# A change to a kernel

A Trainium2 kernel in Tile. Each change is traced through the code before it is run; then its result is given, and at the end why.

## The inputs

From the reference program:

~~~python
kernel_name = 'mk_adaln_d2_jaxref_r8_28c836'
~~~

The reference program's inputs, by name, type and shape:

~~~text
L0_attn_x: float32 [8, 256, 128]
L0_attn_w_qkv: float32 [384, 128]
L0_attn_w_gated: float32 [128, 128]
L0_attn_w_proj: float32 [128, 128]
L0_attn_gn_weight: float32 [128]
L0_attn_gn_bias: float32 [128]
L0_ffn_Wg: float32 [128, 8]
L0_ffn_W1: float32 [8, 128, 512]
L0_ffn_b1: float32 [8, 512]
L0_ffn_W2: float32 [8, 512, 128]
L0_ffn_b2: float32 [8, 128]
L0_c: float32 [8, 128]
L0_wmod: float32 [128, 768]
L1_attn_Wq: float32 [128, 128]
L1_attn_Wk: float32 [128, 128]
L1_attn_Wv: float32 [128, 128]
L1_attn_Wo: float32 [128, 128]
L1_ffn_router_w: float32 [8, 128]
L1_ffn_router_b: float32 [8]
L1_ffn_gate_w: float32 [8, 512, 128]
L1_ffn_up_w: float32 [8, 512, 128]
L1_ffn_down_w: float32 [8, 128, 512]
L1_c: float32 [8, 128]
L1_wmod: float32 [128, 768]
~~~

## The kernel

This version passes the check below. Parts that the changes do not touch are left out, as marked.

~~~python
from contextlib import ExitStack
import numpy as np
import concourse.bass as bass
import concourse.tile as tile
from concourse import mybir
from concourse.masks import make_causal_mask, make_identity
from concourse._compat import with_exitstack
FP = mybir.dt.float32
BF = mybir.dt.bfloat16
I32 = mybir.dt.int32
U32 = mybir.dt.uint32
AF = mybir.ActivationFunctionType
ALU = mybir.AluOpType
AX = mybir.AxisListType
P = 128
B, T, C = 8, 256, 128
NH, HD = 16, 8
NE, FF = 8, 512
NFC = FF // P
G = 4
GT = B * T // G
# ... lines 22 to 28 stand in the diff
EPS = 1e-5
SA, CA, SB, CB = range(4)
MOD_ORDER = (0, 1, 3, 4, 2, 5)
PACE = {
    "a0.kt": 3, "a0.rstd": 3, "a0.xn": 2, "a1.hT": 2, "a1.k": 2, "a1.q": 3, "a1.rstd": 2,
    "a1.stats": 0, "a1.turn": 2, "a1.xn": 0, "att.sums": 2, "att.weights": 0, "blanks": 2,
    "c0.begin": 2, "c0.gw": 3, "c1.begin": 8, "c1.gather": 2, "c1.out": 3, "c1.scale": 2,
    "cl.begin": 4, "cl.pp": 0, "e1.behind": 2, "head10": 0, "head13": 2, "head3": 0, "head9": 0,
    "mod.rows": 2, "n.pp": 0, "n.q": 2, "n.rstd": 2, "op.first": 4, "op.max": 3, "op.place": 0,
    "op.project": 0, "r0.count": 0, "r0.hot": 0, "r0.logits": 0, "r0.rstd": 4, "r0.top": 0,
    "r0.xn": 0, "r1.count": 0, "r1.logits": 0, "r1.rstd": 4, "ret.scores": 2, "ret.sums": 2,
}
@with_exitstack
def kernel_body(
    ctx: ExitStack,
    tc: tile.TileContext,
    x_in: bass.AP,
    l0_w: bass.AP,
    l0_gn: bass.AP,
    l0_wg: bass.AP,
    l0_ew: bass.AP,
    l0_b2: bass.AP,
    l0_c: bass.AP,
    l0_wmod: bass.AP,
    l1_w: bass.AP,
    l1_wr: bass.AP,
    l1_br: bass.AP,
    l1_ew: bass.AP,
    l1_c: bass.AP,
    l1_wmod: bass.AP,
    rope: bass.AP,
    headcols: bass.AP,
    headdiag: bass.AP,
    headpairs: bass.AP,
    out: bass.AP,
):
    nc = tc.nc
    const = ctx.enter_context(tc.tile_pool(name="const", bufs=1))
    ew = ctx.enter_context(tc.tile_pool(name="ew", bufs=6))
    wk = ctx.enter_context(tc.tile_pool(name="wk", bufs=2))
    sm = ctx.enter_context(tc.tile_pool(name="sm", bufs=3))
    ps = ctx.enter_context(tc.tile_pool(name="ps", bufs=2, space=bass.MemoryType.PSUM))
    def load(name, src, tag=None):
        t = const.tile(list(src.shape), FP, tag=tag or name, name=name)
# ... lines 73 to 77 left out
    xg.append(load("x0", x_view[0]))
# ... lines 79 to 82 left out
    for g in range(1, G):
        xg.append(load(f"x{g}", x_view[g]))
    cols_sb = load("cols", headcols)
    diag_sb = load("diag", headdiag)
    pairs_sb = load("pairs", headpairs)
    gn_sb = load("gn", l0_gn)
    wg_sb = load("wg", l0_wg)
    b2_sb = load("b2", l0_b2)
    c1_sb = load("c1", l1_c)
    wmod1_sb = load("wmod1", l1_wmod, "wmod")
    w1a_sb = load("w1a", l1_w)
# ... lines 94 to 103 stand in the diff
    nc.vector.tensor_copy(ident16, ident)
    cmask = const.tile([P, P], BF, tag="cmask", name="cmask")
    make_causal_mask(nc, cmask, mask_val=-1e30)
    tri = const.tile([P, P], FP, tag="tri", name="tri")
    nc.gpsimd.memset(tri, 1.0)
    nc.gpsimd.affine_select(
        out=tri, in_=tri, compare_op=ALU.is_ge, fill=0.0, base=0,
        pattern=[[1, P]], channel_multiplier=-1,
    )
    mhalf = const.tile([P, NTL], FP, tag="mhalf", name="mhalf")
    nc.gpsimd.memset(mhalf, -0.5)
    iota = const.tile([P, NE], FP, tag="iota", name="iota")
    nc.gpsimd.iota(iota, pattern=[[1, NE]], base=0, channel_multiplier=0,
# ... lines 117 to 129 stand in the diff
        vtiles.append(vzt)
        vz.append(vzt[:, : 4 * P].rearrange("p (j c) -> p j c", j=4))
        vd.append(
            vzt.rearrange("p (j x) -> p j x", x=P + HD)[:, :, :P]
            .rearrange("p j (i m) -> p j i m", i=4)[:, :, :, :HD]
        )
    ones16 = const.tile([P, P], BF, tag="ones16", name="ones16")
    zmax, tag_no = [], [0]
    for u in range(2):
        zmax.append(const.tile([P, 4, 4, 32], BF, tag=f"zmax{u}", name=f"zmax{u}"))
    def bank(tag, name):
        return ps.tile([P, 512], FP, tag=tag, name=name, bufs=NSC if tag == "sc" else 8 - NSC)
    sides = []
    def tick():
        for side in list(sides):
            if next(side, True):
                sides.remove(side)
    def hop(step):
        for _ in range(PACE.get(step, 1)):
            yield
    def ticks(step):
        for _ in range(PACE.get(step, 1)):
            tick()
    def settle():
        while sides:
            tick()
    def blanks():
# ... lines 157 to 159 left out
        nc.gpsimd.memset(ones16, 1.0)
        nc.gpsimd.memset(before16, 1.0)
        nc.gpsimd.affine_select(
            out=before16, in_=before16, compare_op=ALU.is_gt, fill=0.0, base=0,
            pattern=[[1, P]], channel_multiplier=-1,
        )
        nc.gpsimd.memset(upto, 1.0)
        nc.gpsimd.affine_select(
# ... lines 168 to 186 stand in the diff
    made = {}
    def modulation(layer, c_sb, wmod_sb):
        sc = const.tile([P, B], FP, tag=f"sc{layer}", name=f"sc{layer}")
        nc.scalar.activation(sc, c_sb, AF.Silu)
        yield from hop("mod.silu")
        pm = bank("sc", f"pmod{layer}")
        pmv = pm[:, : 4 * B].rearrange("p (s b) -> p s b", s=4)
        for s in range(4):
            nc.tensor.matmul(pmv[:, s, :], lhsT=wmod_sb[:, s, :], rhs=sc, start=True, stop=True)
        mod = const.tile([P, 4, B], FP, tag=f"mod{layer}", name=f"mod{layer}")
        nc.vector.tensor_copy(mod, pmv)
        for s in (CA, CB):
            nc.vector.tensor_scalar(mod[:, s, :], mod[:, s, :], 1.0, None, ALU.add)
        gates = const.tile([P, B, 2, P], FP, tag=f"gates{layer}", name=f"gates{layer}")
        rows = const.tile([P, B, 2, P], FP, tag="rows", name=f"rows{layer}")
        made[layer] = (mod, gates, rows)
        for b in range(0, B, 2):
            yield from hop("mod.next")
            if b % 4 == 0:
                scb = wk.tile([P, 4, P], FP, tag="hm", name=f"scb{layer}_{b}")
                nc.vector.tensor_copy(scb, sc[:, b : b + 4].unsqueeze(2).to_broadcast([P, 4, P]))
                yield from hop("mod.scb")
            pg = bank("sc", f"pg{layer}_{b}")
            for n in range(2):
                nc.tensor.matmul(
                    pg[:, n * 256 : (n + 1) * 256], lhsT=scb[:, b % 4 + n, :],
                    rhs=wmod_sb[:, 4:6, :], start=True, stop=True,
                )
            sign = wk.tile([P, 512], FP, tag="t1", name=f"sign{layer}_{b}")
            nc.vector.tensor_scalar(sign, pg, 0.0, 0.5, ALU.is_ge, ALU.subtract)
            size = wk.tile([P, 512], FP, tag="t2", name=f"size{layer}_{b}")
            nc.scalar.activation(size, pg, AF.Abs, scale=2.0)
            nc.vector.scalar_tensor_tensor(
                gates[:, b : b + 2].rearrange("p b s c -> p (b s c)"),
                size, 0.5, sign, ALU.max, ALU.mult,
            )
            yield from hop("mod.rows")
            pr = bank("sc", f"pr{layer}_{b}")
            for n in range(2):
                nc.tensor.matmul(
                    pr[:, n * 256 : (n + 1) * 256], lhsT=scb[:, b % 4 + n, :],
                    rhs=wmod_sb[:, 2:4, :], start=True, stop=True,
                )
            prv = pr.rearrange("p (b s c) -> p b s c", b=2, s=2)
            nc.scalar.copy(rows[:, b : b + 2, 0, :], prv[:, :, 0, :])
            nc.scalar.activation(rows[:, b : b + 2, 1, :], prv[:, :, 1, :], AF.Identity, bias=1.0)
    def transposed(key, tiles):
        pt = bank("sc", f"pt_{key}")
        for t, src in enumerate(tiles):
            nc.tensor.transpose(pt[:, t * P : (t + 1) * P], src, ident)
        return pt
    def inv_std(key, var, n):
        ve = sm.tile([P, n], FP, tag=f"ve{n}", name=f"ve_{key}")
        nc.vector.tensor_scalar(ve, var, EPS, None, ALU.add)
        rstd = sm.tile([P, n], FP, tag=f"rstd{n}", name=f"rstd_{key}")
        nc.gpsimd.tensor_tensor(rstd, ve, mhalf[:, :n], ALU.pow)
        return rstd
    def modulated_norm(key, g, layer, shift, scale, got, hm=None):
        st = sm.tile([P, NTL, 6], FP, tag="lnst", name=f"lnst_{key}", bufs=2)
        mv = sm.tile([P, NTL, 2], FP, tag="lnmv", name=f"lnmv_{key}")
# ... lines 247 to 254 left out
        for n in range(2):
            for t in (2 * n, 2 * n + 1):
                nc.vector.tensor_scalar(
                    xn[:, t, :], xg[g][:, t, :], mv[:, t, 0:1], rstd[:, t : t + 1],
                    ALU.subtract, ALU.mult,
                )
            if hm is not None:
                b, rows = 2 * g + n, made[layer][2]
                part = hm[:, 2 * n : 2 * n + 2, :]
                sc, sh = (rows[:, b, i, :].unsqueeze(1).to_broadcast([P, 2, P]) for i in (1, 0))
                nc.gpsimd.tensor_tensor(part, xn[:, 2 * n : 2 * n + 2, :], sc, ALU.mult)
                nc.gpsimd.tensor_tensor(part, part, sh, ALU.add)
# ... lines 267 to 269 left out
        hT = wk.tile([P, GT], FP, tag="hT", name=f"hT_{key}", bufs=3)
# ... lines 271 to 277 left out
        got.append(hT)
        yield from hop(f"{key[:2]}.hT")
    def by_channel(name, w, hT):
        p = bank("sc", name)
        nc.tensor.matmul(p, lhsT=w, rhs=hT, start=True, stop=True)
        return p
    def by_token(name, hT, w):
        p = bank("sc", name)
# ... lines 286 to 291 left out
    def add_gated(key, g, gates, which, y, tmp=None, add=nc.gpsimd):
        if tmp is None:
            tmp = wk.tile([P, NTL, P], FP, tag="t3", name=f"res_{key}", bufs=1)
        for n in range(2):
            gt = gates[:, 2 * g + n, which, :].unsqueeze(1).to_broadcast([P, 2, P])
            nc.vector.tensor_tensor(
                tmp[:, 2 * n : 2 * n + 2, :], y[:, 2 * n : 2 * n + 2, :], gt, ALU.mult
            )
        add.tensor_tensor(xg[g], xg[g], tmp, ALU.add)
    def masked(name, src):
        nc.gpsimd.affine_select(
            out=src, in_=src, compare_op=ALU.is_ge, fill=0.0, base=0,
            pattern=[[0, 4], [1, P]], channel_multiplier=-1,
        )
    def placed(name, tag, src):
        z = wk.tile([P, 4, T], FP, tag=tag, name=name)
        for j in range(4):
            col = cols_sb[:, 0, j : j + 1]
            if j % 2 == 0:
                nc.scalar.activation(z[:, j, :], src, AF.Copy, scale=col)
            else:
                nc.gpsimd.tensor_scalar(z[:, j, :], src, col, 1.0, ALU.mult, ALU.mult)
        return z
# ... lines 315 to 321 stand in the diff
        both = sm.tile([P, HT + 1, NE], BF, tag="both", name=f"both_{key}", bufs=2)
        nc.gpsimd.memset(both[:, HT, :], 0.0)
        lg = sm.tile(sh, FP, tag="lg", name=f"lg_{key}", bufs=2)
        mx = sm.tile(sh, FP, tag="mx", name=f"mx_{key}", bufs=2)
        mi = sm.tile(sh, U32, tag="mi", name=f"mi_{key}", bufs=2)
        for u in range(HG):
            g = HG * half + u
            while g not in ready:
# ... lines 330 to 332 left out
            hm = wk.tile([P, NTL, P], FP, tag="hm", name=f"hm_{key}_{u}")
            yield from modulated_norm(f"{key}_{u}", g, layer, SB, CB, got, hm)
            (hT,) = got
            p = bank("sc", f"plg_{key}_{u}")
            pv = p[:, : NTL * NE].rearrange("p (t e) -> p t e", t=NTL)
            for t in range(NTL):
                nc.tensor.matmul(
                    pv[:, t, :], lhsT=hT[:, t * P : (t + 1) * P], rhs=wr, start=True, stop=True
# ... lines 341 to 347 stand in the diff
            else:
                nc.vector.tensor_tensor(
                    lg[:, tiles, :], pv, bias.unsqueeze(1).to_broadcast([P, NTL, NE]), ALU.add
                )
            for t in range(u * NTL, (u + 1) * NTL):
                nc.vector.max(mx[:, t, :], lg[:, t, :])
                nc.vector.max_index(mi[:, t, :], mx[:, t, :], lg[:, t, :])
            yield from hop(f"r{layer}.top")
        at = sm.tile([P, 2, HT], FP, tag="at", name=f"at_{key}", bufs=2)
        nc.vector.tensor_copy(at, mi[:, :, 0:2].rearrange("p t k -> p k t"))
        pick = wk.tile([P, 2, HT, NE], FP, tag="pick", name=f"pick_{key}")
        for k in range(2):
            nc.vector.tensor_tensor(
                pick[:, k], iota.unsqueeze(1).to_broadcast(sh),
                at[:, k, :].unsqueeze(2).to_broadcast(sh), ALU.is_equal,
            )
        nc.vector.tensor_tensor(both[:, :HT, :], pick[:, 0], pick[:, 1], ALU.add)
        w = sm.tile([P, 4, HT], FP, tag="w2", name=f"w2_{key}")
        d, e = w[:, 2, :], w[:, 3, :]
        nc.vector.tensor_tensor(d, mx[:, :, 1], mx[:, :, 0], ALU.subtract)
        yield from hop(f"r{layer}.both")
        nc.scalar.activation(e, d, AF.Exp)
        pc = bank("sc", f"pc_{key}")[:, : (HT + 1) * NE].rearrange("p (t e) -> p t e", e=NE)
        nc.tensor.matmul(pc, lhsT=before16, rhs=both, start=True, stop=False, skip_group_check=True)
        for t in range(HT):
            nc.tensor.matmul(
                pc[:, t + 1 :, :], lhsT=ones16,
                rhs=both[:, t, :].unsqueeze(1).to_broadcast([P, HT - t, NE]),
                start=False, stop=(t == HT - 1), skip_group_check=True,
            )
        yield from hop(f"r{layer}.count")
        nc.vector.tensor_scalar(d, e, 1.0, None, ALU.add)
        nc.vector.reciprocal(w[:, 0, :], d)
# ... lines 381 to 389 stand in the diff
        nc.vector.tensor_tensor(big, upto, need.unsqueeze(1).to_broadcast([P, NE, NE]), ALU.mult)
        ends = sm.tile([P, NE], FP, tag="ends", name=f"ends_{key}", bufs=2)
# ... lines 392 to 403 stand in the diff
        )
        slot_f = sm.tile([P, 2, HT], FP, tag="slf", name=f"slf_{key}", bufs=2)
        nc.vector.tensor_reduce(slot_f, mine, AX.X, ALU.add)
        slot = sm.tile([P, 2, HT], I32, tag="slot", name=f"slot_{key}")
        nc.vector.tensor_copy(slot, slot_f)
        row = sm.tile([P, 2, HT], I32, tag="row", name=f"row_{key}", bufs=2)
        nc.vector.tensor_tensor(row, slot, low_bits, ALU.bitwise_and)
        part = sm.tile([P, 2, 2, HT], FP, tag="part", name=f"part_{key}")
        nc.vector.tensor_copy(part[:, 1], row)
# ... lines 413 to 435 stand in the diff
        for t in range(HT + 2):
            if t < HT:
                for k in range(2):
                    hot = sm.tile([P, P], BF, tag="hot", name=f"hot_{key}_{k}_{t}", bufs=4)
                    nc.vector.tensor_scalar(
                        hot, row16, part[:, 1, k, t : t + 1], None, ALU.is_equal
# ... lines 442 to 448 stand in the diff
                        pown, lhsT=hots[2 * (t - 2) + k], rhs=owner[:, :, k, t - 2, :],
                        start=(t == 2 and k == 0), stop=(t == HT + 1 and k == 1),
# ... lines 451 to 552 stand in the diff
        yield from hop(f"c{layer}.begin")
        gates = made[layer][1]
        if layer == 0:
            gw = wk.tile([P, 2, HT, NE], FP, tag="mine", name=f"gw_{key}", bufs=1)
            for k in range(2):
                nc.vector.tensor_tensor(
                    gw[:, k], pick[:, k], w[:, k, :].unsqueeze(2).to_broadcast([P, HT, NE]),
                    ALU.mult,
                )
            nc.vector.tensor_tensor(gw[:, 0], gw[:, 0], gw[:, 1], ALU.add)
            yield from hop("c0.gw")
        yks, accs = {}, []
        for at in range(HT + 2):
            u, t = divmod(at, NTL)
            if at < HT:
                if t == 0:
                    accs.append(wk.tile([P, NTL, P], FP, tag="y0", name=f"acc_{key}_{u}"))
                yk = wk.tile([P, 2, P], FP, tag="yk", name=f"yk_{key}_{at}", bufs=4)
# ... lines 571 to 577 stand in the diff
                    )
                    if k == 0:
                        yield from hop(f"c{layer}.gather")
            if at >= 2:
                u, t = divmod(at - 2, NTL)
                if layer == 0 and t == NTL - 2:
                    pw = bank("sc", f"pw_{key}_{u}")
                    for j in range(NTL):
                        nc.tensor.transpose(
                            pw[:NE, j * P : (j + 1) * P], gw[:, 0, u * NTL + j, :], ident
                        )
                    gwT = wk.tile([P, GT], FP, tag="t3", name=f"gwT_{key}_{u}", bufs=1)[:NE, :]
                    nc.scalar.copy(gwT, pw[:NE, :])
                yk, acc = yks[at - 2], accs[u]
                nc.scalar.activation(
                    acc[:, t, :], yk[:, 0, :], AF.Copy, scale=w[:, 0, at - 2 : at - 1]
# ... lines 594 to 597 left out
            nc.vector.scalar_tensor_tensor(
                acc[:, t, :], yk[:, 1, :], w[:, 1, at - 2 : at - 1], acc[:, t, :],
                ALU.mult, ALU.add,
# ... lines 601 to 603 left out
            g = HG * half + u
            if layer == 0:
                pb = by_token(f"pb_{key}_{u}", gwT, b2_sb)
                yield from hop("c0.b2")
                nc.vector.tensor_tensor(acc, acc, pb, ALU.add)
            add_gated(f"{key}_{u}", g, gates, 1, acc, acc, add)
# ... lines 610 to 613 left out
    def rotated(name, w, ws, hT, tab):
        t1 = wk.tile([P, 2, T], FP, tag="t1", name=f"{name}_1")
        t2 = wk.tile([P, 2, T], FP, tag="t2", name=f"{name}_2")
        for dst, wt, i in ((t1, w, tab), (t2, ws, tab + 1)):
            p = by_channel(f"p{name}{i}", wt, hT).rearrange("p (b t) -> p b t", b=2)
            nc.vector.tensor_tensor(
                dst, p, rope_sb[:, i, :].unsqueeze(1).to_broadcast([P, 2, T]), ALU.mult
            )
        r = wk.tile([P, GT], FP, tag=name[0] + "r", name=name)
        nc.gpsimd.tensor_tensor(r.rearrange("p (b t) -> p b t", b=2), t1, t2, ALU.add)
        return r
    def retention(groups, finished):
        grp, row = {}, {}
        rows = [(g, n) for g in groups for n in range(2)]
        def project(g):
# ... lines 629 to 639 left out
            S = wk.tile([P, 2, P], FP, tag="S", name=f"S_{key}")
            grp[g] = (hT, qr, kr, v, S, y)
            yield from hop("a0.v")
            pk = bank("sc", f"pk_{key}")
# ... lines 644 to 648 left out
            pS = bank("sc", f"pS_{key}")
# ... lines 650 to 654 left out
            nc.vector.tensor_tensor(
                S, pS[:, : 2 * P].rearrange("p (b c) -> p b c", b=2),
                diag_sb[:, 0, :].unsqueeze(1).to_broadcast([P, 2, P]), ALU.mult,
# ... lines 658 to 663 left out
        def scores(at, c):
# ... lines 665 to 668 left out
            for i in range(4):
                part = slice(32 * i, 32 * i + 32)
                sc = bank("sc", f"rs_{g}_{n}_{c}_{i}").rearrange("p (j t) -> p j t", j=4)
                nc.tensor.matmul(
                    sc, lhsT=kr[part, t0 : t0 + P], rhs=z[part, :, c * P : (c + 1) * P],
                    start=True, stop=True,
                )
                scs.append(sc)
            for i in range(4):
                a = wk.tile([P, 4, P], FP, tag="a", name=f"a_{g}_{n}_{c}_{i}", bufs=8)
                if i % 2 == 0:
                    nc.vector.tensor_tensor(
                        a, scs[i], tri.unsqueeze(1).to_broadcast([P, 4, P]), ALU.mult
# ... lines 682 to 685 left out
                as_.append(a)
            return as_
        def sums(at, c, as_):
            g, n = rows[at]
            qr, S, y = grp[g][1], grp[g][4], grp[g][5]
            py = bank("y", f"pr_{g}_{n}_{c}")[:, :P]
            if c == 1:
                t0 = n * T + P
                nc.tensor.matmul(
                    py, lhsT=S[:, n, :], rhs=qr[:, t0 : t0 + P], start=True, stop=False,
                    skip_group_check=True,
                )
            for j in range(4):
                for i in range(4):
                    part = slice(32 * i, 32 * i + 32)
                    nc.tensor.matmul(
                        py[part, :], lhsT=vz[2 * n + c][:, j, part], rhs=as_[i][:, j, :],
                        start=(c == 0 and j == 0), stop=(j == 3), skip_group_check=True,
                    )
            nc.scalar.copy(y[:, n, c * P : (c + 1) * P], py)
# ... lines 706 to 708 left out
        def normed(g, n):
# ... lines 710 to 712 left out
            if n == 0:
                gn[g] = (
                    sm.tile([P, 2, 6], FP, tag="gnst", name=f"gnst_{key}", bufs=2),
                    sm.tile([P, 2, 2], FP, tag="gnmv", name=f"gnmv_{key}"),
# ... lines 717 to 759 left out
        for step, _ in enumerate(project(groups[0])):
# ... lines 761 to 763 left out
        for at, (g, n) in enumerate(rows):
# ... lines 765 to 780 left out
    def hidden0(tag, we, xT):
        h = wk.tile([P, NFC, P], FP, tag="hs", name=f"h_{tag}", bufs=3)
        for half in range(2):
# ... lines 784 to 798 left out
    class Attention:
# ... lines 800 to 847 left out
        def maxima(self, at, c, k):
# ... lines 849 to 853 left out
            for i in range(4):
                sc = bank("sc", f"sm_{tag}_{i}").rearrange("p (j s) -> p j s", j=4)
                if k == c:
                    nc.tensor.matmul(
                        sc, lhsT=ident16, rhs=cmask.unsqueeze(1).to_broadcast([P, 4, P]),
# ... lines 859 to 862 left out
            for i in range(4):
                part = slice(32 * i, 32 * i + 32)
# ... lines 865 to 876 left out
            if k == c:
# ... lines 878 to 881 left out
                rest = sm.tile([P, 4, 4], FP, tag="nrest", name=f"nr_{tag}", bufs=2)
# ... lines 883 to 889 left out
                pt = ps.tile([P, 4, P], BF, tag="sc", name=f"pz_{g}_{n}_{c}", bufs=NSC)
# ... lines 891 to 898 left out
        def weights(self, at, c, k):
# ... lines 900 to 903 left out
            for i in range(4):
                part = slice(32 * i, 32 * i + 32)
                sc = bank("sc", f"se_{tag}_{i}").rearrange("p (j t) -> p j t", j=4)
                nc.tensor.matmul(sc, lhsT=ones16[part, :], rhs=m[part, :, :], start=True, stop=False)
                scs.append(sc)
            s0 = n * T + k * P
            for i in range(4):
                part = slice(32 * i, 32 * i + 32)
                nc.tensor.matmul(
                    scs[i], lhsT=kp[part, s0 : s0 + P], rhs=qz[part, :, c * P : (c + 1) * P],
                    start=False, stop=True,
                )
            for i in range(4):
# ... lines 917 to 920 left out
                es.append(e)
            return es
        def sums(self, at, c, k, es):
            g, n = self.rows[at]
            row = self.row[at]
            if k == 0:
                row["yd"] = bank("y", f"yd_{g}_{n}_{c}")[:, : 2 * P].rearrange(
# ... lines 928 to 940 left out
            if k == c:
                ys_sb = wk.tile([P, 2, P], FP, tag="ydc", name=f"ydc_{g}_{n}_{c}")
                nc.scalar.copy(ys_sb, yd)
                sides.append(self.close(g, n, c, ys_sb))
        def close(self, g, n, c, ys_sb):
            yield from hop("cl.begin")
            pn = bank("sc", f"pn_{g}_{n}_{c}")[:, : 2 * P].rearrange("p (i t) -> p i t", i=2)
# ... lines 948 to 957 left out
            nc.vector.tensor_tensor(self.grp[g][3][:, t0 : t0 + P], pn[:, 0, :], rs, ALU.mult)
# ... lines 959 to 964 left out
        def opening(self):
            self.empty_v()
            for at in (0, 1):
                g, n = self.rows[at]
                if n == 0:
                    yield from self.project(g)
                yield from hop("op.project")
                self.place_k(at)
                yield from hop("op.place")
                if at == 0:
                    yield from hop("op.first")
                    for c, k in ROUNDS:
                        self.maxima(0, c, k)
                        yield from hop("op.max")
                        self.max_rows()
                    self.place_q(0)
            yield from self.project(self.rows[2][0])
        def run(self):
            last = None
            rows = self.rows
            for at in range(len(rows)):
                nxt, prep = at + 1, at + 2
                if prep + 1 < len(rows) and rows[prep + 1][1] == 0:
                    sides.append(self.project(rows[prep + 1][0]))
                for r, (c, k) in enumerate(ROUNDS):
# ... lines 990 to 1005 left out
    def hidden1(tag, we, xT):
        pg = bank("sc", f"pg_{tag}").rearrange("p (f t) -> p f t", f=NFC)
        pu = bank("sc", f"pu_{tag}").rearrange("p (f t) -> p f t", f=NFC)
        for i, p in enumerate((pg, pu)):
            for fc in range(NFC):
                nc.tensor.matmul(
                    p[:, fc, :], lhsT=we[:, i * FF + fc * P : i * FF + (fc + 1) * P], rhs=xT,
# ... lines 1013 to 1015 left out
        nc.scalar.activation(sg, pg, AF.Silu)
        h = wk.tile([P, NFC, P], FP, tag="hs", name=f"h_{tag}", bufs=3)
        nc.vector.tensor_tensor(h, pu, sg, ALU.mult)
        return h
    with tc.manual_schedule():
        sides.append(modulation(0, c0_sb, wmod0_sb))
        sides.append(blanks())
        kept, mixed, attended = set(), set(), set()
# ... lines 1024 to 1041 stand in the diff
            sides.append(routing(half, 1, attended, wr_sb, br_sb))
        attn.run()
        while 1 not in begin:
# ... lines 1045 to 1053 stand in the diff
    f = np.float32
    p = np.arange(P)
    head, dim = p // HD, p % HD
    half = (dim // 2 * 2).astype(f)
    t = np.arange(T, dtype=f)
    inv_freq = (f(1.0) / f(10000.0) ** (half / f(HD))).astype(f)
    angle = (inv_freq[:, None] * t[None, :]).astype(np.float64)
    cos, sin = np.cos(angle), np.sin(angle)
    base = ((half + f(0.4) * f(HD)) / f(1.4 * HD)).astype(np.float64)
    power = (np.arange(T) - T // 2) / 512.0
    scale = base[:, None] ** power[None, :]
# ... lines 1065 to 1069 left out
    rope = np.stack([cos * fq, sign * sin * fq, cos * fk, sign * sin * fk], axis=1).astype(f)
    place = (head[:, None] % 4 == np.arange(4)[None, :]).astype(np.float64)
    cols = np.stack([place, place * HD**-0.5], axis=1).astype(f)
    same = (head[:, None] == head[None, :]).astype(np.float64)
    diag = np.stack([same, same / HD], axis=1).astype(f)
    pairs = np.zeros((P, 2, 2, P))
    for c in range(P):
        at = 32 * (c // 32) + 16 * (c // HD % 2)
# ... lines 1078 to 1080 left out
def _laid_out(i):
    a = {k: np.asarray(v) for k, v in i.items()}
    pairs = np.arange(C) ^ 1
    wq, wk, wv = np.split(a["L0_attn_w_qkv"], 3, axis=0)
    l0_w = [wq.T, wq[pairs].T, wk.T, wk[pairs].T, wv.T, a["L0_attn_w_gated"].T, a["L0_attn_w_proj"].T]
    l1_w = [a[f"L1_attn_{n}"].T for n in ("Wq", "Wk", "Wv", "Wo")]
    def mods(w):
        return w.reshape(C, 6, C)[:, list(MOD_ORDER), :]
    return {
        "x_in": a["L0_attn_x"].reshape(B * T, C),
        "l0_w": np.stack(l0_w, axis=1),
        "l0_gn": np.stack([a["L0_attn_gn_weight"], a["L0_attn_gn_bias"]], axis=1),
        "l0_wg": a["L0_ffn_Wg"],
        "l0_ew": np.concatenate(
            [
                a["L0_ffn_W1"],
                a["L0_ffn_b1"].reshape(NE, NFC, P).transpose(0, 2, 1),
                a["L0_ffn_W2"].reshape(NE, NFC, P, C).transpose(0, 2, 1, 3).reshape(NE, P, FF),
            ],
            axis=2,
# ... lines 1101 to 1104 left out
        "l1_w": np.stack(l1_w, axis=1),
        "l1_wr": a["L1_ffn_router_w"].T,
        "l1_br": a["L1_ffn_router_b"],
        "l1_ew": np.concatenate(
            [
                a["L1_ffn_gate_w"].transpose(0, 2, 1),
                a["L1_ffn_up_w"].transpose(0, 2, 1),
                a["L1_ffn_down_w"].reshape(NE, C, NFC, P).transpose(0, 3, 2, 1).reshape(NE, P, FF),
            ],
            axis=2,
# ... lines 1115 to 1119 left out
def kernel(**inputs):
# ... lines 1121 to 1124 left out
    for name, a in _laid_out(inputs).items():
        a = np.ascontiguousarray(a)
        arrays[f"in_{name}_dram"] = a
        args.append(
            nc.dram_tensor(
# ... lines 1130 to 1132 left out
    args.append(nc.dram_tensor("out_0_dram", (B * T, C), FP, kind="ExternalOutput").ap())
# ... lines 1134 to 1136 left out
    return r.results[0]["out_0_dram"].reshape(B, T, C)
~~~

## The check

Each version is built for the chip and then run in the instruction-level simulator with its race detector on. The run must end, and the outputs must be finite and agree with the reference within bounds. A version can fail by a data race, a semaphore race, a deadlock, NaN or inf, wrong values, a read of memory that it has not written, or a refusal by the build. The simulator fills memory that was never written with NaN and refuses most reads of bytes that still belong to an earlier tile. Tile gives a tile its slot at its first write; tiles of one tag take their slots in the order in which the code first writes them, while other ready work may be reordered; a deadlock over slots is found when the kernel is built.

## Change 1, to the kernel above

~~~diff
--- before.py
+++ after.py
@@ -22,7 +22,14 @@
 NTL = GT // P
 HG = 2
 HT = HG * NTL
+NB = (2 * G * NTL * P + NE * (P - 1)) // P
+EARLY = -(-(2 * HT * P - NE * (P - 1)) // P)
 NS = (2 * HT * P + NE * (P - 1)) // P
+LATE = NB - EARLY
+CHUNKS = [(j, min(j + 3, EARLY)) for j in range(0, EARLY, 3)]
+CHUNKS += [(j, min(j + NTL, NS)) for j in range(EARLY, NS, NTL)]
+CHUNKS += [(j, min(j + NTL, NB)) for j in range(NS, NB, NTL)]
+CHUNK_OF = {j: q for q, (a, b) in enumerate(CHUNKS) for j in range(a, b)}
 W0 = 2 * FF + NFC
 AHEAD = 16
 NSC = 7
@@ -94,10 +101,8 @@
     wr_sb = load("wr", l1_wr)
     br_sb = const.tile([P, NE], FP, tag="br", name="br_sb")
     nc.sync.dma_start(out=br_sb, in_=l1_br.partition_broadcast(P))
-    xs, ys = [], []
-    for half in range(G // HG):
-        xs.append(tc.dram_tile([HT * P, C], FP, name=f"xs{half}"))
-        ys.append(tc.dram_tile([NS * P, C], FP, name=f"ys{half}"))
+    xs = tc.dram_tile([G * GT, C], FP, name="xs")
+    ys = tc.dram_tile([NB * P, C], FP, name="ys")
     ident = const.tile([P, P], FP, tag="ident", name="ident")
     make_identity(nc, ident)
     ident16 = const.tile([P, P], BF, tag="ident16", name="ident16")
@@ -117,13 +122,13 @@
                    allow_small_or_imprecise_dtypes=True)
     before16 = const.tile([P, P], BF, tag="before16", name="before16")
     upto = const.tile([P, NE, NE], FP, tag="upto", name="upto")
-    marks = const.tile([P, NE, HT], FP, tag="marks", name="marks")
+    marks = const.tile([P, 2, NE, HT], FP, tag="marks", name="marks")
     row16 = const.tile([P, P], BF, tag="row16", name="row16")
-    block = const.tile([P, NS], FP, tag="block", name="block")
+    block = const.tile([P, NB], FP, tag="block", name="block")
     token_row = const.tile([P, 1], FP, tag="token_row", name="token_row")
-    token_tile = const.tile([P, 2, HT], FP, tag="token_tile", name="token_tile")
+    token_tile = const.tile([P, 2, 2, HT], FP, tag="token_tile", name="token_tile")
     low_bits = const.tile([P, 2, HT], I32, tag="low_bits", name="low_bits")
-    slot_no = const.tile([P, NS, NE], FP, tag="slot_no", name="slot_no")
+    seven = const.tile([P, 1], I32, tag="seven", name="seven")
     vz, vd, vtiles = [], [], []
     for t in range(NTL):
         vzt = const.tile([P, 4 * (P + HD)], FP, tag=f"vz{t}", name=f"vz{t}")
@@ -168,19 +173,20 @@
             out=upto, in_=upto, compare_op=ALU.is_ge, fill=0.0, base=0,
             pattern=[[1, NE], [-1, NE]], channel_multiplier=0,
         )
-        nc.gpsimd.iota(marks, pattern=[[0, NE], [P, HT]], base=0, channel_multiplier=0,
-                       allow_small_or_imprecise_dtypes=True)
+        for half in range(2):
+            nc.gpsimd.iota(marks[:, half], pattern=[[0, NE], [P, HT]], base=P - 1 + half,
+                           channel_multiplier=0, allow_small_or_imprecise_dtypes=True)
         nc.gpsimd.iota(row16, pattern=[[1, P]], base=0, channel_multiplier=0,
                        allow_small_or_imprecise_dtypes=True)
-        nc.gpsimd.iota(block, pattern=[[1, NS]], base=0, channel_multiplier=0,
+        nc.gpsimd.iota(block, pattern=[[1, NB]], base=0, channel_multiplier=0,
                        allow_small_or_imprecise_dtypes=True)
         nc.gpsimd.iota(token_row, pattern=[[0, 1]], base=0, channel_multiplier=1,
                        allow_small_or_imprecise_dtypes=True)
-        nc.gpsimd.iota(token_tile, pattern=[[0, 2], [1, HT]], base=0, channel_multiplier=0,
-                       allow_small_or_imprecise_dtypes=True)
+        for half in range(2):
+            nc.gpsimd.iota(token_tile[:, half], pattern=[[0, 2], [1, HT]], base=half * HT,
+                           channel_multiplier=0, allow_small_or_imprecise_dtypes=True)
         nc.gpsimd.iota(low_bits, pattern=[[0, 2], [0, HT]], base=P - 1, channel_multiplier=0)
-        nc.gpsimd.iota(slot_no, pattern=[[1, NS], [0, NE]], base=0, channel_multiplier=0,
-                       allow_small_or_imprecise_dtypes=True)
+        nc.gpsimd.iota(seven, pattern=[[0, 1]], base=NE - 1, channel_multiplier=0)
         yield from hop("blanks")
         for z in zmax:
             nc.gpsimd.memset(z, 0.0)
@@ -315,7 +321,7 @@
     def place_v(v, n):
         for t in (2 * n, 2 * n + 1):
             nc.gpsimd.tensor_copy(vd[t], v[:, t, :].rearrange("p (i j e) -> p j i e", i=4, j=4))
-    routed = {}
+    routed, halfway = {}, {}
     def route(layer, half, ready, wr, bias):
         key = f"r{layer}_{half}"
         sh = [P, HT, NE]
@@ -341,7 +347,7 @@
                 )
             yield from hop(f"r{layer}.logits")
             nc.scalar.dma_start(
-                out=xs[half].rearrange("(u t p) c -> u p t c", p=P, t=NTL)[u], in_=hm
+                out=xs.rearrange("(g t p) c -> g p t c", p=P, t=NTL)[g], in_=hm
             )
             if bias is None:
                 nc.vector.tensor_copy(lg[:, tiles, :], pv)
@@ -381,9 +387,24 @@
         nc.vector.tensor_tensor(w[:, 1, :], e, w[:, 0, :], ALU.mult)
         pos = sm.tile([P, HT + 1, NE], FP, tag="pos", name=f"pos_{key}", bufs=2)
         nc.vector.tensor_copy(pos, pc)
+        if half == 0:
+            left = sm.tile([P, NE], FP, tag="left", name=f"left_{key}", bufs=1)
+            base2 = sm.tile([P, NE], FP, tag="base2", name=f"base2_{key}", bufs=1)
+            past = sm.tile([P, 3, NE], FP, tag="past", name=f"past_{key}", bufs=1)
+            known = sm.tile([P, NS], FP, tag="known", name=f"known_{key}", bufs=1)
+            halfway[layer] = (left, base2, past, known)
+        else:
+            while layer not in halfway:
+                yield
+            left, base2, past, known = halfway[layer]
         big = sm.tile([P, NE, NE], FP, tag="big", name=f"big_{key}", bufs=2)
+        count = pos[:, HT, :]
+        if half == 1:
+            total = sm.tile([P, NE], FP, tag="total", name=f"total_{key}", bufs=1)
+            nc.vector.tensor_tensor(total, count, left, ALU.add)
+            count = total
         nc.vector.tensor_tensor(
-            big, pos[:, HT, :].unsqueeze(2).to_broadcast([P, NE, HT]), marks, ALU.is_gt
+            big, count.unsqueeze(2).to_broadcast([P, NE, HT]), marks[:, half], ALU.is_gt
         )
         need = sm.tile([P, NE], FP, tag="need", name=f"need_{key}", bufs=2)
         nc.vector.tensor_reduce(need, big, AX.X, ALU.add)
@@ -392,12 +413,38 @@
         nc.vector.tensor_reduce(ends, big, AX.X, ALU.add)
         first = sm.tile([P, NE], FP, tag="first", name=f"first_{key}", bufs=2)
         nc.vector.tensor_tensor(first, ends, need, ALU.subtract)
+        step = sm.tile([P, NE], FP, tag="step", name=f"step_{key}", bufs=2)
         yield from hop(f"r{layer}.ends")
         at_slot = sm.tile(sh, FP, tag="lg", name=f"as_{key}", bufs=2)
-        nc.vector.scalar_tensor_tensor(
-            at_slot, first.unsqueeze(1).to_broadcast(sh), float(P), pos[:, :HT, :],
-            ALU.mult, ALU.add,
-        )
+        over = sm.tile(sh, FP, tag="over", name=f"over_{key}", bufs=1)
+        if half == 0:
+            all_full = ends[:, NE - 1 : NE]
+            nc.vector.tensor_tensor(step, iota, ends, ALU.subtract)
+            nc.vector.tensor_scalar(step, step, all_full, float(P), ALU.add, ALU.mult)
+            nc.vector.scalar_tensor_tensor(
+                over, need.unsqueeze(1).to_broadcast(sh), float(P), pos[:, :HT, :],
+                ALU.mult, ALU.is_le,
+            )
+            nc.vector.tensor_tensor(
+                over, over, step.unsqueeze(1).to_broadcast(sh), ALU.mult
+            )
+            nc.vector.scalar_tensor_tensor(
+                at_slot, first.unsqueeze(1).to_broadcast(sh), float(P), pos[:, :HT, :],
+                ALU.mult, ALU.add,
+            )
+        else:
+            nc.vector.tensor_tensor(step, first, iota, ALU.subtract)
+            nc.vector.tensor_scalar(step, step, float(NE - 1), float(P), ALU.add, ALU.mult)
+            nc.vector.tensor_tensor(
+                over, pos[:, :HT, :], left.unsqueeze(1).to_broadcast(sh), ALU.add
+            )
+            nc.vector.scalar_tensor_tensor(
+                over, over, float(P), step.unsqueeze(1).to_broadcast(sh), ALU.is_ge, ALU.mult
+            )
+            nc.vector.tensor_tensor(
+                at_slot, pos[:, :HT, :], base2.unsqueeze(1).to_broadcast(sh), ALU.add
+            )
+        nc.vector.tensor_tensor(at_slot, at_slot, over, ALU.add)
         mine = wk.tile([P, 2, HT, NE], FP, tag="mine", name=f"mine_{key}", bufs=1)
         nc.vector.tensor_tensor(
             mine, pick, at_slot.unsqueeze(1).to_broadcast([P, 2, HT, NE]), ALU.mult
@@ -413,23 +460,32 @@
         nc.vector.tensor_tensor(part[:, 0], slot_f, part[:, 1], ALU.subtract)
         nc.vector.tensor_scalar(part[:, 0], part[:, 0], 1.0 / P, None, ALU.mult)
         yield from hop(f"r{layer}.part")
-        past = wk.tile([1, NS, NE], FP, tag="past", name=f"past_{key}", bufs=1)
+        ex = sm.tile([P, 1], I32, tag="ex", name=f"ex_{key}")
+        ex_f = sm.tile([P, 1], FP, tag="exf", name=f"exf_{key}", bufs=1)
+        behind = sm.tile([P, 3, NE], FP, tag="behind", name=f"behind_{key}", bufs=1)
+        if half == 0:
+            nc.vector.tensor_scalar(behind[:, 0, :], ends, token_row[:, 0:1], None, ALU.is_le)
+            nc.vector.tensor_reduce(ex_f, behind[:, 0, :], AX.X, ALU.add)
+            nc.vector.tensor_copy(ex, ex_f)
+        else:
+            nc.vector.tensor_tensor(past[:, 2, :], past[:, 2, :], ends, ALU.add)
+            nc.vector.tensor_scalar(behind, past, token_row[:, 0:1], None, ALU.is_le)
+            nc.vector.tensor_reduce(ex_f, behind, AX.XY, ALU.add)
+            nc.vector.tensor_scalar(ex, ex_f, float(3 * NE - 1), None, ALU.min)
+            nc.vector.tensor_tensor(ex, ex, seven, ALU.bitwise_and)
+        lo, n_blocks = ((0, NS), (EARLY, LATE))[half]
+        per = [P, 2, HT, n_blocks]
+        owner = wk.tile(
+            [P, 2, 2, HT, LATE], BF, tag="owner", name=f"owner_{key}", bufs=1
+        )[..., :n_blocks]
         nc.vector.tensor_tensor(
-            past, ends[0:1, :].unsqueeze(1).to_broadcast([1, NS, NE]), slot_no[0:1], ALU.is_le
-        )
-        ex_f = sm.tile([1, NS], FP, tag="exf", name=f"exf_{key}", bufs=1)
-        nc.vector.tensor_reduce(ex_f, past, AX.X, ALU.add)
-        ex = sm.tile([1, NS], I32, tag="ex", name=f"ex_{key}")
-        nc.vector.tensor_scalar(ex, ex_f, float(NE - 1), None, ALU.min)
-        per = [P, 2, HT, NS]
-        owner = wk.tile([P, 2, 2, HT, NS], BF, tag="owner", name=f"owner_{key}", bufs=1)
-        nc.vector.tensor_tensor(
-            owner[:, 1], block.unsqueeze(1).unsqueeze(1).to_broadcast(per),
+            owner[:, 1],
+            block[:, lo : lo + n_blocks].unsqueeze(1).unsqueeze(1).to_broadcast(per),
             part[:, 0].unsqueeze(3).to_broadcast(per), ALU.is_equal,
         )
         nc.vector.tensor_scalar(owner[:, 0], owner[:, 1], token_row[:, 0:1], None, ALU.mult)
         nc.vector.tensor_tensor(
-            owner[:, 1], owner[:, 1], token_tile.unsqueeze(3).to_broadcast(per), ALU.mult
+            owner[:, 1], owner[:, 1], token_tile[:, half].unsqueeze(3).to_broadcast(per), ALU.mult
         )
         yield from hop(f"r{layer}.owner")
         hots = []
@@ -442,7 +498,9 @@
                     )
                     hots.append(hot)
             if t == 2:
-                pown = bank("sc", f"pown_{key}")[:, : 2 * NS].rearrange("p (i j) -> p i j", i=2)
+                pown = bank("sc", f"pown_{key}")[:, : 2 * n_blocks].rearrange(
+                    "p (i j) -> p i j", i=2
+                )
             if t >= 2:
                 for k in range(2):
                     nc.tensor.matmul(
@@ -451,102 +509,129 @@
                     )
             if t % 2 == 1:
                 yield from hop(f"r{layer}.hot")
-        token = sm.tile([P, NS], I32, tag="token", name=f"token_{key}")
-        low = sm.tile([P, NS], FP, tag="low", name=f"low_{key}", bufs=1)
+        token = sm.tile([P, LATE], I32, tag="token", name=f"token_{key}")
+        low = sm.tile([P, LATE], FP, tag="low", name=f"low_{key}", bufs=1)[:, :n_blocks]
         nc.vector.tensor_copy(low, pown[:, 0, :])
-        nc.vector.scalar_tensor_tensor(token, pown[:, 1, :], float(P), low, ALU.mult, ALU.add)
+        if half == 0:
+            nc.vector.scalar_tensor_tensor(
+                known, pown[:, 1, :], float(P), low, ALU.mult, ALU.add
+            )
+            nc.vector.tensor_copy(token[:, :EARLY], known[:, :EARLY])
+            nc.vector.scalar_tensor_tensor(left, need, -float(P), pos[:, HT, :], ALU.mult, ALU.add)
+            nc.vector.tensor_scalar(base2, iota, all_full, float(P), ALU.add, ALU.mult)
+            nc.vector.tensor_tensor(base2, base2, left, ALU.add)
+            nc.vector.tensor_copy(past[:, 0, :], ends)
+            nc.vector.tensor_scalar(past[:, 1, :], iota, all_full, 1.0, ALU.add, ALU.add)
+            nc.vector.tensor_scalar(
+                past[:, 2, :], all_full.to_broadcast([P, NE]), float(NE), None, ALU.add
+            )
+        else:
+            n = NS - EARLY
+            nc.vector.tensor_tensor(low[:, :n], low[:, :n], known[:, EARLY:], ALU.add)
+            nc.vector.scalar_tensor_tensor(
+                token, pown[:, 1, :], float(P), low, ALU.mult, ALU.add
+            )
         yield from hop(f"r{layer}.token")
         routed[layer, half] = (slot, w, pick, ex, token)
     raw, begin, gathered = {}, set(), {}
-    def gather(layer, half, j):
-        q, t = j // NTL, j % NTL
+    def known_rows(layer, j):
+        return (layer, int(j >= EARLY)) in routed
+    def gather(layer):
+        j = gathered.get(layer, 0)
+        q = CHUNK_OF[j]
+        t = j - CHUNKS[q][0]
         if t == 0:
-            raw[layer, half, q] = wk.tile(
-                [P, NTL, P], FP, tag="xr", name=f"xr_{layer}_{half}_{q}", bufs=AHEAD // NTL
-            )
+            raw[layer, q] = wk.tile(
+                [P, NTL, P], FP, tag="xr", name=f"xr_{layer}_{q}", bufs=AHEAD // NTL
+            )
+        half = int(j >= EARLY)
         token = routed[layer, half][4]
-        gathered[layer, half] = j + 1
+        col = j - half * EARLY
+        gathered[layer] = j + 1
         nc.gpsimd.indirect_dma_start(
-            out=raw[layer, half, q][:, t, :], out_offset=None, in_=xs[half][:, :],
-            in_offset=bass.IndirectOffsetOnAxis(ap=token[:, j : j + 1], axis=0),
+            out=raw[layer, q][:, t, :], out_offset=None,
+            in_=xs[: HT * P, :] if half == 0 else xs[:, :],
+            in_offset=bass.IndirectOffsetOnAxis(ap=token[:, col : col + 1], axis=0),
         )
-    def begun(layer, half):
-        for j in range(2 * NTL):
-            gather(layer, half, j)
-            if j == NTL - 1:
+    def begun(layer):
+        for j in range(EARLY):
+            gather(layer)
+            if j == CHUNKS[0][1] - 1:
                 begin.add(layer)
             yield from hop("begun")
-    def experts(layer, half, blob, hidden, following=None):
-        ex = routed[layer, half][3]
-        ys_view = ys[half].rearrange("(j p) c -> p j c", p=P)
+    def experts(layer, blob, hidden, half_left):
+        ys_view = ys.rearrange("(j p) c -> p j c", p=P)
         def turn(q):
-            n = min(NTL, NS - q * NTL)
-            key = f"{layer}_{half}_{q}"
-            xr = raw[layer, half, q]
+            a, b = CHUNKS[q]
+            while gathered[layer] < b:
+                if known_rows(layer, gathered[layer]):
+                    gather(layer)
+                else:
+                    tick()
+            n = b - a
+            key = f"{layer}_{q}"
+            xr = raw[layer, q]
             pt = transposed(f"s{key}", [xr[:, t, :] for t in range(n)])
             xT = wk.tile([P, NTL, P], FP, tag="t2", name=f"xT_{key}")
             nc.scalar.copy(xT[:, :n, :].rearrange("p t c -> p (t c)"), pt[:, : n * P])
             return xT
         full = []
         def matrices(j):
+            ex = routed[layer, int(j >= EARLY)][3]
             src = blob[bass.ds(
-                nc.sync.value_load(ex[0:1, j : j + 1], min_val=0, max_val=NE - 1), 1
+                nc.sync.value_load(ex[j : j + 1, 0:1], min_val=0, max_val=NE - 1), 1
             ), :, :].rearrange("e p w -> p (e w)")
-            we = ew.tile([P, W0], FP, tag="ew", name=f"we_{layer}_{half}_{j}")
+            we = ew.tile([P, W0], FP, tag="ew", name=f"we_{layer}_{j}")
             if layer == 0:
                 nc.sync.dma_start(out=we, in_=src)
                 return we, we[:, W0 - FF :]
             nc.sync.dma_start(out=we[:, : 2 * FF], in_=src[:, : 2 * FF])
-            wd = wk.tile([P, FF], FP, tag="a", name=f"wd_{layer}_{half}_{j}", bufs=8)
+            wd = wk.tile([P, FF], FP, tag="a", name=f"wd_{layer}_{j}", bufs=8)
             nc.sync.dma_start(out=wd, in_=src[:, 2 * FF :])
             return we, wd
         def leave(j, w2, h, yr):
-            py = bank("sc", f"py_{layer}_{half}_{j}")[:, :P]
+            py = bank("sc", f"py_{layer}_{j}")[:, :P]
             for fc in range(NFC):
                 nc.tensor.matmul(
                     py, lhsT=h[:, fc, :], rhs=w2[:, fc * C : (fc + 1) * C],
                     start=(fc == 0), stop=(fc == NFC - 1),
                 )
-            nc.vector.tensor_copy(yr[:, j % NTL, :], py)
-            if j % NTL == NTL - 1 or j == NS - 1:
-                full.append((j // NTL * NTL, j + 1, yr))
+            a, b = CHUNKS[CHUNK_OF[j]]
+            nc.vector.tensor_copy(yr[:, j - a, :], py)
+            if j == b - 1:
+                full.append((a, b, yr))
         def store():
-            for q, end, yr in full:
-                nc.scalar.dma_start(out=ys_view[:, q:end, :], in_=yr[:, : end - q, :])
+            for a, b, yr in full:
+                nc.scalar.dma_start(out=ys_view[:, a:b, :], in_=yr[:, : b - a, :])
+                if b == NS:
+                    half_left()
             full.clear()
         xT = {0: turn(0)}
         hiddens = []
-        ahead = [(layer, half, j) for j in range(gathered[layer, half], NS)]
-        if following:
-            ahead += [(*following, j) for j in range(AHEAD)]
         def onward(j):
-            if ahead and ahead[0][:2] in routed:
-                part, at = ahead[0][1:]
-                if at // NTL + (part - half) * -(-NS // NTL) < j // NTL + AHEAD // NTL:
-                    gather(*ahead.pop(0))
-        for j in range(NS):
-            q = j // NTL
+            b = gathered[layer]
+            if b < NB and known_rows(layer, b) and CHUNK_OF[b] < CHUNK_OF[j] + AHEAD // NTL:
+                gather(layer)
+        for j in range(NB):
+            q = CHUNK_OF[j]
+            a, b = CHUNKS[q]
             onward(j)
-            if j % NTL == 0:
-                yr = wk.tile([P, NTL, P], FP, tag="yr", name=f"yr_{layer}_{half}_{q}")
+            if j == a:
+                yr = wk.tile([P, NTL, P], FP, tag="yr", name=f"yr_{layer}_{q}")
             we, w2 = matrices(j)
-            h = hidden(f"{layer}_{half}_{j}", we, xT[q][:, j % NTL, :])
+            h = hidden(f"{layer}_{j}", we, xT[q][:, j - a, :])
             ticks(f"e{layer}.hidden")
             store()
             if len(hiddens) == PACE.get(f"e{layer}.behind", 1):
                 leave(*hiddens.pop(0))
             onward(j)
             ticks(f"e{layer}.leave")
-            if j % NTL == 2 and (q + 1) * NTL < NS:
+            if j == min(a + 2, b - 1) and q + 1 < len(CHUNKS):
                 xT[q + 1] = turn(q + 1)
             hiddens.append((j, w2, h, yr))
         for more in hiddens:
             leave(*more)
         store()
-        for more in ahead:
-            while following not in routed:
-                tick()
-            gather(*more)
     def combined(layer, half, finished, add=nc.gpsimd):
         key = f"c{layer}_{half}"
         slot, w, pick, _, _ = routed[layer, half]
@@ -571,7 +656,8 @@
                 yks[at] = yk
                 for k in range(2):
                     nc.gpsimd.indirect_dma_start(
-                        out=yk[:, k, :], out_offset=None, in_=ys[half][:, :],
+                        out=yk[:, k, :], out_offset=None,
+                        in_=ys[: NS * P, :] if half == 0 else ys[:, :],
                         in_offset=bass.IndirectOffsetOnAxis(
                             ap=slot[:, k, at : at + 1], axis=0
                         ),
@@ -1024,18 +1110,18 @@
         def routing(half, *rest):
             yield from route(rest[0], half, *rest[1:])
             if half == 0:
-                yield from begun(rest[0], half)
+                yield from begun(rest[0])
         for half in range(2):
             sides.append(routing(half, 0, kept, wg_sb, None))
         retention(range(G), kept.add)
         while 0 not in begin:
             tick()
-        experts(0, 0, l0_ew, hidden0, (0, 1))
         sides.append(modulation(1, c1_sb, wmod1_sb))
         attn = Attention(range(G), mixed, attended.add)
-        sides.append(combined(0, 0, mixed.add))
-        sides.append(attn.opening())
-        experts(0, 1, l0_ew, hidden0)
+        def prepared():
+            sides.append(combined(0, 0, mixed.add))
+            sides.append(attn.opening())
+        experts(0, l0_ew, hidden0, prepared)
         settle()
         sides.append(combined(0, 1, mixed.add))
         for half in range(2):
@@ -1045,9 +1131,7 @@
             tick()
         def leaves(queue):
             return lambda g: queue.dma_start(out=out_view[g], in_=xg[g])
-        experts(1, 0, l1_ew, hidden1, (1, 1))
-        sides.append(combined(1, 0, leaves(nc.scalar)))
-        experts(1, 1, l1_ew, hidden1)
+        experts(1, l1_ew, hidden1, lambda: sides.append(combined(1, 0, leaves(nc.scalar))))
         sides.append(combined(1, 1, leaves(nc.sync), nc.vector))
         settle()
 def _constants():
~~~

### Trace

1. The diff, hunk by hunk.
 - Constants: NB, EARLY, LATE, CHUNKS, CHUNK_OF.
 - DRAM: one `xs` [2048, C] and one `ys` [NB*P, C] replace a pair each.
 - Const tiles: `marks` and `token_tile` gain a half axis, `block` widens, `seven` replaces `slot_no`; the iotas follow.
 - `route`: `xs` store indexed by g; new sm tags `left`, `base2`, `past`, `known` (bufs=1, handed over by `halfway`), `total`, `step`, `over`, `behind`; `ex` becomes [P,1]; `owner`, `token`, `low` are LATE wide.
 - `gather`, `begun`, `experts`: one pass per layer over NB blocks, tags `xr`, `yr`, `t2`, `ew`, `a`.
 - `combined`: gathers from a slice of `ys`.
 - Driver: one `experts` call per layer, `half_left` callback, `modulation(1, ...)` queued before any layer 0 expert.

2. Constants. NB = (4096+1016)//128 = 39. EARLY = ceil(1032/128) = 9. NS = 3064//128 = 23. LATE = 30. CHUNKS are (0,3),(3,6),(6,9),(9,13),(13,17),(17,21),(21,23),(23,27),(27,31),(31,35),(35,39): 11 chunks, none wider than NTL.

3. Half 0 slots. `marks[:, 0]` = 127+128t and is_gt give need = floor(count/128), at most 8 for 1024 tokens. F = `ends[:, NE-1]` is at least 9 because at most 1016 rows are left over. For pos >= need*128, `step` = (e-ends+F)*128, so at_slot = pos-need*128+(F+e)*128. The largest used block is F+7: F=15 gives 22 < NS. F=16 leaves no leftover rows. Half 0 stays inside 23 blocks.

4. Half 1 slots. `marks[:, 1]` = 128+128t gives ceil(total/128)-1 extra blocks; total is at most 1151, hence 8. `base2` = (e+F)*128+left continues the shared block. With pos+left >= 128, `step` = (first-e+7)*128 moves the row to block F+7+first+(pos+left)//128, so F+8 onward. Does an expert with an empty leftover break NB? Its block count is (c+128)/128 if half 1 has no rows for it either; at most seven can be so, floor((4096+896+127)/128) = 39. It fits.

5. Experts per block. `past` rows hold ends0, F+1+i, and F+8+ends1. For j<F the count is the expert. For j=F+e it is 8+e. For j=F+8+x it is 16+expert. Past the end, min 23. The AND with `seven` gives 0..7 in each case. In half 0, `ex` can be 8 on partitions >= F, but `int(j >= EARLY)` reads only j<9<=F. `value_load` now takes partition j instead of column j; nothing in the Trainium skill forbids a single-element register load there.

6. Tokens. `token_tile` base 8 for half 1 matches `xs.rearrange("(g t p) c ...")[g]` with g=HG*half+u. Values <=127 and <=15 are exact in bf16. In blocks 9..22, `low[:, :14] += known[:, 9:]` joins two disjoint sets. Half 0 writes `token[:, :9]` only, and `col` < 9 reads only that. `pown` is 60 columns in one bank, and each instruction reading it has one PSUM input, within the limit that the Trainium skill's PSUM page states for VectorE.

7. Is `left` read before it is written? `halfway[layer]` is set before half 0 writes `left`, `base2`, `past`, `known`; half 1 reads `left` at `total`. Half 0 needs 3 more ticks in layer 0 (ends, part, owner; hot is 0) and about 8 in layer 1. Half 1 reaches `total` only after group 3 is in `ready`, whereas half 0 needed group 1. Four rows of retention or attention, each with several ticks, lie between. The same tick advances both, half 0 first. The lead holds.

8. New bufs=1 tags. `over`, `behind`, `exf`, `total` are first written and last read without a yield between, or are followed by the same route. `left`, `known`, `past`, `base2` of layer 1 are written after `settle()`, when layer 0's half 1 has read them. Closed.

9. `begun` calls `gather(layer)` nine times regardless of `gathered`. If `onward` also gathered meanwhile, `begun` would overrun to j=9 and look up `routed[layer, 1]`. It starts once half 0 is routed and takes nine ticks, while retention of groups 2 and 3 (or attention) still runs; `experts` then starts at 9. Timing closes it.

10. `xr`: four slots; `onward` admits chunk q+3 at most while j is in q, whose predecessor in the slot, q-1, was transposed by `turn(q-1)`. `turn(3)` runs at j=8 and ticks until `routed[0,1]` exists; no input of that route is produced by experts. `xT` on `t2`: for chunks of 3 and 2 the turn comes after the last hidden; for 4 only hidden(a+3) follows, with no tick before it. `yr`: the store of q is emitted before the first write of q+2.

11. `ys`: `half_left` fires on b==23, after the store of chunk (21,23) is emitted; `combined(·,0)` reads `ys[: NS*P, :]`, all stored. Half 0 gathers read `xs[: HT*P, :]`, disjoint from half 1's stores. Layer 1 overwrites follow `settle()`, and Tile tracks DRAM accesses of a tile.

12. `modulation(1, ...)` now runs while `routing(1, 0, ...)` may be unfinished. Tag `rows` has one slot in const: `rows1` is first written about 6 ticks after the append (silu, next, scb, rows 2), and rows0 is read by `modulated_norm` for group 3. Can `rows1` come first in the code? If group 3 enters `kept` right at retention's end, the route reaches `hm` after a stats hop and `r0.rstd` 4, at about the same tick and earlier in `sides`. If `normed` finishes later, `rows1` comes first. The lines that call `finished` are left out. In that order the `rows1` write waits for rows0's release, and a ScalarE queue kept strictly in code order would put group 3's remaining work behind it. Other ready work may be reordered, though: `pr` holds at most four `sc` banks of seven, and `hm` still finds a slot, since `scb` is released by its matmuls. The printed lines do not force a cycle.

13. Bank pressure for layer 1: between `pown` and its copy lie four ticks, at most 2×(pg, pu, py) and one transpose, seven banks; earlier ones have been read by then and can be freed.

14. Space: `slot_no` and the old `past` leave (736 bytes each); the additions are of similar size.

15. Forecast. The slot arithmetic, the expert map and the token merge all agree. The riskiest new access is half 1's read of `left`, closed by `while g not in ready` together with the lead in ticks. A slot deadlock over `rows` (step 12) remains possible but is not shown. A pass is somewhat more likely than not.

Verdict before the run: it passes the check (chance of passing: 59 in 100).

### Result

The version deadlocked.

~~~text
DeadlockException: Deadlock detected!
Tile rows1_1601 (needed by I-1708, InstTensorCopy from kernel.py::237) is waiting for a slot of tag 'rows' of pool 'const' (bufs=1); all of that tag's slots are held by rows0_189.
Tile we_0_8_1958 (needed by I-1959, InstDMACopy from kernel.py::586) is waiting for a slot of tag 'ew' of pool 'ew' (bufs=6); all of that tag's slots are held by we_0_2_1680, we_0_3_1726, we_0_4_1771, we_0_5_1816, we_0_6_1874, we_0_7_1915.
If the tiles on a line above must be live at the same time, raise bufs= for their tag or give some of them another tag.
  line 1218, in kernel: with tile.TileContext(nc) as tc:
~~~

## Trying a fix

Step 12 found it: `rows1` comes before `rows0`'s last reads in code order. Tag `rows` has one slot, held by `rows0_189`, so the I-1708 copy waits. `we_0_8_1958`, behind six held `ew` slots, is the jam's other end. Queueing `modulation(1, ...)` before `experts` set this off; queue it in `prepared`.

~~~diff
--- before.py
+++ after.py
@@ -1117,7 +1117,7 @@
         while 0 not in begin:
             tick()
-        sides.append(modulation(1, c1_sb, wmod1_sb))
         attn = Attention(range(G), mixed, attended.add)
         def prepared():
+            sides.append(modulation(1, c1_sb, wmod1_sb))
             sides.append(combined(0, 0, mixed.add))
             sides.append(attn.opening())
~~~

`prepared` runs after the store that ends at block 23. Chunks from block 9 on need `routed[0, 1]`, so every read of `rows0` already stands in the code. `modulation` is first in `sides`, so `made[1]` exists before `attn.opening()` uses it, as before the change. No tile is added. The risk is a second jam over `t2`, `hm` or the `sc` banks, since fewer blocks now cover these sides, or a fault in the merged pass that the deadlock hid. Chance of passing: 80 in 100.

The patched version passed the check.

The run confirms that queueing `modulation(1, ...)` in `prepared` clears the slot deadlock; the patched version was not run on a chip. The patch cures the fault for the check. It moves the modulation from before block 0 of layer 0 to block 24, later than the order over `rows` needs: `turn(3)`, called in block 8, already waits until half 1 is routed. That `made[1]` exists before `attn.opening()` uses it rests on left-out lines of `Attention.project`. "Step 12 found it" is too strong: that step left the order open. That `we_0_8_1958` is "the jam's other end" was not shown.

## Why change 1 failed

`rows` is a const tag with bufs=1, so `rows1` gets its slot only when `rows0` is released, after its last read. The order that is safe without any reordering puts that read before the new tile's first write in the code. Otherwise the build depends on whether the remaining reads can be scheduled while the write waits. Here the write of `rows1`, `nc.scalar.copy(rows[:, b : b + 2, 0, :], prv[:, :, 0, :])`, waited for a slot that `rows0` never gave up. The message does not name the reads that were still outstanding; that they are those of `routing(1, 0, ...)` follows from the code and from the patch that passed.

Before the change, `experts(0, 0, l0_ew, hidden0, (0, 1))` protected these lines. Its closing loop `while following not in routed: tick()` ran until half 1 of layer 0 was routed. The change deletes that loop and queues `modulation(1, ...)` before the single `experts` call of layer 0, when half 1 need not be routed yet.

On a chip. The build stops while the instructions are being ordered, so no program exists and nothing reaches a chip.

The trace in hindsight. Step 12 went wrong. It found the right place, `rows1` being written while `routing(1, 0, ...)` may be unfinished, and then dismissed it with "Other ready work may be reordered" and "The printed lines do not force a cycle". Reordering did not save this build. The tie it estimated ("at about the same tick") was left undecided, and step 15 then named half 1's read of `left` as the riskiest access. It kept the deadlock over `rows` as a possibility but forecast a pass. The removed `for more in ahead` loop was never asked what its `while following not in routed` had been waiting for. Step 12 judged the order with `rows1` first by looking at `sc` banks and `hm`, which the message does not mention, and step 13 gave no account of the `ew` slots that it does. The patched version changes nothing but where the modulation is queued, and it passed.

To carry over. When a change moves the start of a generator that writes a tile of a shared tag, or deletes a loop that waited for other work, find the tile whose slot the new tile takes; with bufs=1 it is the one before. Check that every reader of that tile is still emitted before the new tile's first write, or that the readers left over can run while that write and the work queued behind it wait.
